# A change to a kernel

A Trainium2 kernel in raw Bass for eight cores. Each change is traced through the code before it is run; then its result is given, and at the end why.

## The inputs

From the reference program:

~~~python
kernel_name = 'mk_macaron_d1_jaxref_1024_4acb8f'
def setup_inputs(seed: int = 0):
    np.random.seed(seed)
    _w = jnp.asarray
    def _L0_attn_setup():
        import jax, jax.numpy as jnp
        import numpy as np
        N_HEADS = 16
        key = jax.random.key(seed)
        k1, k2 = jax.random.split(key)
        B, N, D = (2, 2048, 1024)
        hidden_states = jax.random.normal(k1, (B, N, D), dtype=jnp.float32)
        std = 0.02 / np.sqrt(2.0 * 24 * D)
        queries_weight = jax.random.normal(k2, (D, D), dtype=jnp.float32) * std
        return {'hidden_states': hidden_states, 'queries_weight': queries_weight}
    _L0_attn_in = _L0_attn_setup()
    def _L0_ffn_setup():
        import jax, jax.numpy as jnp
        import numpy as np
        B, N, D = (4, 2048, 1024)
        SPARSITY = 0.01
        key = jax.random.key(seed)
        k1, k2, k3 = jax.random.split(key, 3)
        x = jax.random.normal(k1, (B, N, D), dtype=jnp.float32)
        spatial = jax.random.normal(k2, (D, D), dtype=jnp.float32) * 0.02
        freq = jnp.fft.fft(spatial, axis=-1)
        k = int(D * SPARSITY)
        mag = jnp.abs(freq)
        kth = jax.lax.top_k(mag, k)[0][:, -1:]
        w_sparse = jnp.where(mag >= kth, freq, 0.0 + 0j)
        bias = jax.random.normal(k3, (D,), dtype=jnp.float32) * 0.01
        return {'x': x, 'w_freq_real': jnp.real(w_sparse).astype(jnp.float32), 'w_freq_imag': jnp.imag(w_sparse).astype(jnp.float32), 'bias': bias}
    _L0_ffn_in = _L0_ffn_setup()
    _d = {
        "L0_attn_hidden_states": _L0_attn_in["hidden_states"],
        "L0_attn_queries_weight": _L0_attn_in["queries_weight"],
        "L0_ffn_w_freq_real": _L0_ffn_in["w_freq_real"],
        "L0_ffn_w_freq_imag": _L0_ffn_in["w_freq_imag"],
        "L0_ffn_bias": _L0_ffn_in["bias"],
    }
    _x0 = _d["L0_attn_hidden_states"]
    _d["L0_attn_hidden_states"] = jax.random.normal(jax.random.fold_in(jax.random.key(seed), 1), (8, 4096, 1024), dtype=_x0.dtype)
    del _x0
    return _d
~~~

## The kernel

This version passes the check below. Parts that the changes do not touch are left out, as marked.

~~~python
import contextlib
import numpy as np
import concourse.bass as bass
import concourse.mybir as mybir
from concourse.bass_utils import run_bass_kernel_spmd
F32 = mybir.dt.float32
F16 = mybir.dt.float16
F32R = mybir.dt.float32r
BF16 = mybir.dt.bfloat16
AF = mybir.ActivationFunctionType
ALU = mybir.AluOpType
AX = mybir.AxisListType
D = 1024
T = 4096
NG = T // 128
NP = NG // 2
NH = 16
EPS = 1e-5
SPL = 128.0
SPH = 80.0
WS = 256.0
QK = 1.0 / 512.0
VS = 8.0
VA = (1.0 - 1.0 / (VS * VS)) ** 0.5
TINY = 1e-36
TS = 4096.0
NSLOT = 6
RING = [(1, 0), (1, 1)]
# ... lines 29 to 32 left out
RPOS = {item: i + 2 for i, item in enumerate(RING)}
BANKS = [0, 1, 4, 5, 2, 3, 6, 7]
GSLOT = {(0, 0): 0, (1, 0): 512, (1, 1): 1024, (0, 1): 1536}
def build_program():
    nc = bass.Bass("TRN2", target_bir_lowering=False)
    d_x = nc.dram_tensor("x", [T, D], F32, kind="ExternalInput")
    d_wq = nc.dram_tensor("wq", [D, D], F32, kind="ExternalInput")
    d_wra = nc.dram_tensor("wra", [512, D], F32, kind="ExternalInput")
    d_wrb = nc.dram_tensor("wrb", [512, D], F32, kind="ExternalInput")
    d_wia = nc.dram_tensor("wia", [512, D], F32, kind="ExternalInput")
    d_wib = nc.dram_tensor("wib", [512, D], F32, kind="ExternalInput")
    d_row0 = nc.dram_tensor("row0", [1, 2 * D], F32, kind="ExternalInput")
    d_bias = nc.dram_tensor("bias", [D], F32, kind="ExternalInput")
    d_tab = nc.dram_tensor("tab", [D, 1024], F16, kind="ExternalInput")
    d_mask = nc.dram_tensor("mask128", [128, 128], F32, kind="ExternalInput")
    d_id = nc.dram_tensor("ident", [128, 128], F32, kind="ExternalInput")
    d_out = nc.dram_tensor("out", [T, D], F32, kind="ExternalOutput")
    with contextlib.ExitStack() as S0:
        E0 = S0.enter_context
        with contextlib.ExitStack() as S2:
            ps_all = S2.enter_context(nc.psum_tensor("ps_all", [128, 4096], F32))
        ps_T = E0(nc.psum_tensor("ps_T", [128, 1024], F32))
        ps_A = [E0(nc.psum_tensor("ps_A0", [128, 1024], F32)),
                E0(nc.psum_tensor("ps_A1", [128, 1024], F32))]
        ps_S = E0(nc.psum_tensor("ps_S", [128, 512], F32))
        ps_B = E0(nc.psum_tensor("ps_B", [128, 512], F32))
        def sem(name):
            return E0(nc.semaphore(name))
# ... lines 61 to 98 left out
        m_mv = {k: sem("m_mv%d" % k) for k in (1, 2, 3)}
        m_ve = {k: sem("m_ve%d" % k) for k in (1, 2, 3)}
        m_rs = {k: sem("m_rs%d" % k) for k in (1, 2, 3)}
        m_n = {k: sem("m_n%d" % k) for k in (1, 2, 3)}
        m_b = {k: sem("m_b%d" % k) for k in (1, 3)}
        m_t = {k: sem("m_t%d" % k) for k in (1, 2, 3)}
        m_pu = {k: sem("m_pu%d" % k) for k in (1, 2, 3)}
# ... lines 106 to 125 left out
        s_ones = E0(nc.sbuf_tensor("s_ones", [128, 128], F32))
        smask = E0(nc.sbuf_tensor("smask", [128, 128], F32))
        sid = E0(nc.sbuf_tensor("sid", [128, 128], F32))
        gq = E0(nc.sbuf_tensor("gq", [128, 16], F32))
        sexp = E0(nc.sbuf_tensor("sexp", [128, 2], F32))
        snv = E0(nc.sbuf_tensor("snv", [128, 2], F32))
        scal = E0(nc.sbuf_tensor("scal", [128, 12], F32))
        bnst = {k: [E0(nc.sbuf_tensor("bnst%d%d" % (k, j), [128, 12], F32)) for j in range(2)]
                for k in (1, 2, 3)}
        mv = {k: [E0(nc.sbuf_tensor("mv%d%d" % (k, j), [128, 4], F32)) for j in range(2)]
              for k in (1, 2, 3)}
        rstd = {k: [E0(nc.sbuf_tensor("rstd%d%d" % (k, j), [128, 2], F32)) for j in range(2)]
                for k in (1, 2, 3)}
        with contextlib.ExitStack() as S1:
            E1 = S1.enter_context
            tst = E1(nc.sbuf_tensor("tst", [128, 8192], F16))
            fold = E1(nc.sbuf_tensor("fold", [128, 2048], F32))
            gf = E1(nc.sbuf_tensor("gf", [128, 2048], F32))
            tU = E1(nc.sbuf_tensor("tU", [128, 4096], F32R))
            tV = E1(nc.sbuf_tensor("tV", [128, 4096], F32R))
            gX = E1(nc.sbuf_tensor("gX", [128, 8192], F32R))
            gY = E1(nc.sbuf_tensor("gY", [128, 8192], F32R))
            with contextlib.ExitStack() as S4:
                row0 = S4.enter_context(nc.sbuf_tensor("row0_sb", [1, 2048], F32))
            uX = [E1(nc.sbuf_tensor("uX0", [128, 4096], F32R))]
            uY = [E1(nc.sbuf_tensor("uY0", [128, 4096], F32R))]
            with contextlib.ExitStack() as S4:
                E4 = S4.enter_context
                wst = [E4(nc.sbuf_tensor("wst0", [128, 4096], F32)),
                       E4(nc.sbuf_tensor("wst1", [128, 4096], F32))]
            uX.append(E1(nc.sbuf_tensor("uX1", [128, 4096], F32R)))
            uY.append(E1(nc.sbuf_tensor("uY1", [128, 4096], F32R)))
            junk = E1(nc.sbuf_tensor("junk", [128, 2048], F32))
        nA = [E0(nc.sbuf_tensor("nA%d" % j, [128, 1024], F32)) for j in range(2)]
        R = [E0(nc.sbuf_tensor("R%d" % j, [128, 1024], F32)) for j in range(2)]
        with contextlib.ExitStack() as S1:
            wqA = S1.enter_context(nc.sbuf_tensor("wqA", [128, 4096], F32))
        R += [E0(nc.sbuf_tensor("R%d" % j, [128, 1024], F32)) for j in range(2, NSLOT)]
        with contextlib.ExitStack() as S1:
            wqB = S1.enter_context(nc.sbuf_tensor("wqB", [128, 4096], F32))
        qU = E0(nc.sbuf_tensor("qU", [128, 2048], F16))
        qV = E0(nc.sbuf_tensor("qV", [128, 2048], F16))
        E0(nc.sbuf_tensor("pad5", [128, 1024], F32))
        qX = E0(nc.sbuf_tensor("qX", [128, 2048], F16))
        qY = E0(nc.sbuf_tensor("qY", [128, 2048], F16))
        sX = [E0(nc.sbuf_tensor("sX%d" % j, [128, 2048], F16)) for j in range(2)]
        sY = [E0(nc.sbuf_tensor("sY0", [128, 2048], F16))]
        with contextlib.ExitStack() as S1:
            vc = S1.enter_context(nc.sbuf_tensor("vc", [128, 1024], F32))
        sY.append(E0(nc.sbuf_tensor("sY1", [128, 2048], F16)))
        wMX = E0(nc.sbuf_tensor("wMX", [128, 8192], F16))
        with contextlib.ExitStack() as S1:
            vt = S1.enter_context(nc.sbuf_tensor("vt", [128, 2048], F32))
        vU = [E0(nc.sbuf_tensor("vU%d" % j, [128, 1024], F16)) for j in range(2)]
        vV = [E0(nc.sbuf_tensor("vV%d" % j, [128, 1024], F16)) for j in range(2)]
        sU = [E0(nc.sbuf_tensor("sU0", [128, 1024], F16))]
        sV = [E0(nc.sbuf_tensor("sV0", [128, 1024], F16))]
        wMY = E0(nc.sbuf_tensor("wMY", [128, 8192], F16))
        with contextlib.ExitStack() as S1:
            mst = [S1.enter_context(nc.sbuf_tensor("mst%d" % j, [128, 2048], F32))
                   for j in range(2)]
        sM = [E0(nc.sbuf_tensor("sM%d" % j, [128, 1024], F32)) for j in range(2)]
        n2 = [E0(nc.sbuf_tensor("n2%d" % j, [128, 1024], F32)) for j in range(2)]
        wQX = E0(nc.sbuf_tensor("wQX", [128, 8192], F16))
        sU.append(E0(nc.sbuf_tensor("sU1", [128, 1024], F16)))
        sV.append(E0(nc.sbuf_tensor("sV1", [128, 1024], F16)))
        E0(nc.sbuf_tensor("pad2", [128, 3072], F32))
        wQY = E0(nc.sbuf_tensor("wQY", [128, 8192], F16))
        pU = [E0(nc.sbuf_tensor("pU%d" % j, [128, 1024], F16)) for j in range(2)]
        E0(nc.sbuf_tensor("pad3", [128, 1024], F32))
        pV = [E0(nc.sbuf_tensor("pV%d" % j, [128, 1024], F16)) for j in range(2)]
        E0(nc.sbuf_tensor("pad4", [128, 1024], F32))
        pU.append(E0(nc.sbuf_tensor("pU2", [128, 1024], F16)))
        pV.append(E0(nc.sbuf_tensor("pV2", [128, 1024], F16)))
        sqj = E0(nc.sbuf_tensor("sqj", [128, 1024], F32))
        sbias = E0(nc.sbuf_tensor("sbias", [128, 1024], F32))
        block = E0(nc.Block())
        def tile128(buf, ob, j):
            return buf[:, 1024 * ob + 128 * j:1024 * ob + 128 * (j + 1)]
        def qbank(P, half):
            return 1 - half if P == NP - 1 else half
        def bank(i):
            return ps_all[:, 512 * i:512 * (i + 1)]
        def wqsrc(j):
            return (wqB if j < 4 else wqA)[:, 1024 * (j % 4):1024 * (j % 4 + 1)]
        def sc_(m, i):
            return scal[:, 6 * m + i:6 * m + i + 1]
        def sy_load(sy, g):
            sy.dma_start(R[g % NSLOT][:, :], d_x[128 * g:128 * (g + 1), :]
                         ).then_inc(m_dx[g % NSLOT], 16)
        @block.sync
        def _(sy):
            for t in range(4):
                if t >= 2:
                    sy.wait_ge(m_fold, 2 * (t - 1))
                for n, src_ in enumerate((d_wra, d_wrb, d_wia, d_wib)):
                    sy.dma_start(wst[t % 2][:, 1024 * n:1024 * (n + 1)],
                                 src_[128 * t:128 * (t + 1), :]
                                 ).then_inc((m_dwr if n < 2 else m_dwi)[t % 2], 16)
                if t == 0:
                    sy.dma_start(row0[:, :], d_row0.ap()).then_inc(m_drow, 16)
                sy.dma_start(tst[:, 2048 * t:2048 * (t + 1)].rearrange("p (n a) -> p n a", a=1024),
                             d_tab[256 * t:256 * (t + 1), :].rearrange("(n p) a -> p n a", p=128)
                             ).then_inc(m_dtab[t], 16)
            sy.dma_start(smask[:, :], d_mask.ap()).then_inc(m_dsm, 16)
            sy.dma_start(sid[:, :], d_id.ap()).then_inc(m_dsm, 16)
            sy.dma_start(sbias[:, :], d_bias.ap().unsqueeze(0).broadcast_to([128, D])
                         ).then_inc(m_dbias, 16)
            sy.wait_ge(m_tu, 4)
            sy.wait_ge(m_tv, 4)
            for g in range(2):
                sy_load(sy, g)
            sy.wait_ge(m_gx, 8)
            sy.wait_ge(m_gy, 8)
            sy.wait_ge(m_gq, 4)
            for h in range(2):
                for j in range(4):
                    if h:
                        sy.wait_ge(m_qq, j + 1)
                    r0 = 512 * h + 128 * j
                    sy.dma_start(wqA[:, 1024 * j:1024 * (j + 1)], d_wq[r0:r0 + 128, :]
                                 ).then_inc(m_dq[h], 16)
            sy.wait_ge(m_v, 4)
            for j in range(4):
                sy.dma_start(wqB[:, 1024 * j:1024 * (j + 1)], d_wq[128 * j:128 * (j + 1), :]
                             ).then_inc(m_dq[2], 16)
            sy.wait_ge(m_qx, 4)
            sy.wait_ge(m_qy, 4)
            for g in range(2, NSLOT):
                sy_load(sy, g)
            for g in range(NG - 1):
                sy.wait_ge(m_e[3], g + 1)
                sy.dma_start(d_out[128 * g:128 * (g + 1), :], R[g % NSLOT][:, :]
                             ).then_inc(m_do[g % NSLOT], 16)
                if g + NSLOT < NG:
                    sy.wait_ge(m_do[g % NSLOT], 16 * (g // NSLOT + 1))
                    sy_load(sy, g + NSLOT)
            for h in range(2):
                sy.wait_ge(m_eh, h + 1)
                sy.dma_start(d_out[128 * (NG - 1):T, 512 * h:512 * (h + 1)],
                             R[(NG - 1) % NSLOT][:, 512 * h:512 * (h + 1)]
                             ).then_inc(m_doh, 16)
            for s in range(NSLOT):
                sy.wait_ge(m_do[s], 16 * len(range(s, NG - 1, NSLOT)))
            sy.wait_ge(m_doh, 32)
            sy.wait_ge(m_dsm, 32)
            sy.wait_ge(m_dbias, 16)
        def gp_scales(gp, m, undo):
# ... lines 274 to 280 left out
            gp.tensor_scalar(sc_(m, 2), sc_(m, 0), WS * (SPH - 1.0), None,
                             op0=ALU.mult).then_inc(m_sc[m], 1)
            gp.tensor_scalar(sc_(m, 3), sc_(m, 0), WS * SPH, None,
                             op0=ALU.mult).then_inc(m_sc[m], 1)
            gp.tensor_scalar(sc_(m, 4), sc_(m, 1), undo / WS, None,
                             op0=ALU.mult).then_inc(m_sc[m], 1)
        def gp_rstd(gp, k, g):
            gp.wait_ge(m_mv[k], g + 1)
            if g >= 2:
                gp.wait_ge(m_n[k], g - 1)
            r2 = rstd[k][g % 2]
            if k == 1:
                gp.tensor_scalar(r2[:, 0:1], mv[k][g % 2][:, 1:2], EPS, None,
                                 op0=ALU.add).then_inc(m_ve[k], 1)
            else:
                vs2 = VS * VS if k == 2 else 1.0
                gp.tensor_scalar(r2[:, 0:1], mv[k][g % 2][:, 3:4], 1.0 / D / vs2, EPS / vs2,
                                 op0=ALU.mult, op1=ALU.add).then_inc(m_ve[k], 1)
            gp.wait_ge(m_ve[k], g + 1)
            gp.tensor_tensor(r2[:, 1:2], r2[:, 0:1], sexp[:, 0:1], op=ALU.pow).then_inc(m_rs[k], 1)
        def gp_bias(gp, k, g):
            r = R[g % NSLOT]
            gp.wait_ge(m_n[k], g + 1)
            gp.tensor_tensor(r[:, :], r[:, :], sbias[:, :], op=ALU.add).then_inc(m_b[k], 1)
        @block.gpsimd
        def _(gp):
            gp.memset(s_ones[:, :], 1.0).then_inc(m_ones, 1)
            gp.memset(sexp[:, 0:1], -0.5).then_inc(m_exp, 1)
            gp.memset(sexp[:, 1:2], 0.5).then_inc(m_exp, 1)
            gp.wait_ge(m_exp, 2)
            gp_rstd(gp, 1, 0)
            gp_rstd(gp, 1, 1)
            gp_scales(gp, 0, 0.5)
            gp.wait_ge(m_bh, 1)
            gp.wait_ge(m_my, 2)
            gp_bias(gp, 1, 0)
            gp.wait_ge(m_my, 4)
            gp_bias(gp, 1, 1)
            gp_scales(gp, 1, 1.0 / QK)
            gp.wait_ge(m_v, 4)
            for j in range(2):
                gp.memset(sU[j][:, :], 0.0).then_inc(m_sz, 1)
                gp.memset(sV[j][:, :], 0.0).then_inc(m_sz, 1)
            gp_rstd(gp, 2, 0)
            for P in range(NP):
                a, b, a1, b1, a2, b2 = [2 * P - 2 + i for i in range(6)]
                gp_rstd(gp, 2, b1)
                if P < NP - 1:
                    gp_rstd(gp, 1, a2)
                if P:
                    gp.wait_ge(m_n[2], b1 + 1)
                    gp_bias(gp, 3, b)
                if P < NP - 1:
                    gp_rstd(gp, 1, b2)
                    gp.wait_ge(m_n[1], b2 + 1)
                    gp_bias(gp, 1, a2)
                    gp_bias(gp, 1, b2)
                gp_rstd(gp, 3, a1)
                if P < NP - 1:
                    gp_rstd(gp, 2, a2)
                    gp.wait_ge(m_n[2], a2 + 1)
                gp_bias(gp, 3, a1)
                gp_rstd(gp, 3, b1)
            gp_bias(gp, 3, NG - 1)
        def pe_transpose(pe, k, g, src):
            pe.wait_ge(m_n[k], g + 1)
            for i in range(8):
                last = pe.matmul(ps_T[:, 128 * i:128 * (i + 1)], src[:, 128 * i:128 * (i + 1)],
                                 sid[:, :], is_transpose=True,
                                 start=(i % 4 == 0), stop=(i % 4 == 3))
            last.then_inc(m_t[k], 1)
        def pe_t_read(pe, k, g):
            pe.wait_ge(m_pu[k], g + 1)
            pe.wait_ge(m_pv[k], g + 1)
        def pe_ffn(pe, k, g, a, parts):
            i = RPOS[k, g] % 3
            for part in parts:
                if part == 0:
                    pe.wait_ge(m_pu[k], g + 1)
                if part == 4:
                    pe.wait_ge(m_pv[k], g + 1)
                plane, w = ((pU[i], wMX), (pV[i], wMY))[part // 4]
                for kb in range(2 * (part % 4), 2 * (part % 4) + 2):
                    for h in range(2):
                        last = pe.matmul(ps_A[a][:, 512 * h:512 * (h + 1)],
                                         plane[:, 128 * kb:128 * (kb + 1)],
                                         w[:, 1024 * kb + 512 * h:1024 * kb + 512 * (h + 1)],
                                         start=(part == 0 and kb == 0),
                                         stop=(part == 7 and kb == 7))
                if part == 7:
                    last.then_inc(m_f[k], 1)
        def pe_ffn_halves(pe, g, a):
            i = RPOS[3, g] % 3
            pe.wait_ge(m_pu[3], g + 1)
            for h in range(2):
                for n, (plane, w) in enumerate(((pU[i], wMX), (pV[i], wMY))):
                    if n == 1 and h == 0:
                        pe.wait_ge(m_pv[3], g + 1)
                    for kb in range(8):
                        last = pe.matmul(ps_A[a][:, 512 * h:512 * (h + 1)],
                                         plane[:, 128 * kb:128 * (kb + 1)],
                                         w[:, 1024 * kb + 512 * h:1024 * kb + 512 * (h + 1)],
                                         start=(n == 0 and kb == 0), stop=(n == 1 and kb == 7))
                last.then_inc(m_fh, 1)
        def pe_first(pe, g, blocks, opens, closes):
            i = RPOS[1, g] % 3
            if opens:
                pe.wait_ge(m_pu[1], g + 1)
            for n, (plane, w) in enumerate(((pU[i], wMX), (pV[i], wMY))):
                if opens and n:
# ... lines 391 to 400 left out
        def pe_query(pe, P, blocks):
            for ob in blocks:
                slot = ps_A[qbank(P, ob // 4)][:, 256 * (ob % 4):256 * (ob % 4 + 1)]
                for kb in range(8):
                    pe.matmul(slot, tile128(wQX, kb, ob), qU[:, 256 * kb:256 * (kb + 1)],
                              start=(kb == 0), stop=False)
                if P == 0 and ob == 0:
                    pe.wait_ge(m_pv[2], 2)
                    pe.wait_ge(m_qy, 8)
                for kb in range(8):
                    last = pe.matmul(slot, tile128(wQY, kb, ob), qV[:, 256 * kb:256 * (kb + 1)],
                                     start=False, stop=(kb == 7))
                if ob % 2:
                    last.then_inc(m_q, 1)
        def pe_score(pe, g, w):
            P, j = g // 2, g % 2
            dst = ps_T
            pe.wait_ge(m_px, 4 * P + 2 * w + 2)
            pe.wait_ge(m_py, 4 * P + 2 * w + 2)
            for p in range(4 * w, 4 * w + 4):
                t0 = 256 * p + 128 * j
                for n, (kk, qq) in enumerate(((qU, qX), (qV, qY))):
                    for half in range(2):
                        c0 = 512 * half + 128 * (p % 4)
                        rows = slice(64 * half, 64 * half + 64)
                        last = pe.matmul(dst[:, c0:c0 + 128], kk[rows, t0:t0 + 128],
                                         qq[rows, t0:t0 + 128],
                                         start=(p % 4 == 0 and n == 0), stop=(p % 4 == 3 and n == 1),
                                         tile_position=(64 * half, 0), skip_group_check=True)
            last.then_inc(m_s, 1)
# ... lines 431 to 474 left out
        def _(pe):
# ... lines 476 to 496 left out
            for at in range(4):
# ... lines 498 to 507 left out
                for i, (n, x, y) in enumerate(order):
                    if at == 2 and i == 2:
                        pe_t_read(pe, 1, 0)
                    if at == 3 and i == 3:
                        pe.wait_ge(m_vt, 6)
                        pe.wait_ge(m_qq, 8)
                        pe.matmul(ps_A[0][:, 0:8], s_ones[:, :], gq[:, 8:16], start=True,
                                  stop=True).then_inc(m_nm, 1)
                    if at == 0 and i < 2:
                        pe.wait_ge(m_ux, 8 + BANKS.index(n) + 1)
                        pe.wait_ge(m_uy, 8 + BANKS.index(n) + 1)
                    if at == 0 and i == 2:
# ... lines 520 to 523 left out
                        pe.matmul(ps_all[:, 3584:3588], s_ones[:, :], gq[:, 0:4], start=True,
                                  stop=True).then_inc(m_nm, 1)
                    b = bank(4 * (at % 2) + n)
                    for r in range(4 * y, 4 * y + 4):
# ... lines 528 to 549 left out
            for P in range(NP - 1):
# ... lines 551 to 563 left out
                    pe_ffn(pe, 3, b, 1, range(4))
                if P:
                    pe_t_read(pe, 2, b1)
                    pe_transpose(pe, 1, a2, nA[0])
                    pe_ffn(pe, 3, b, 1, range(4, 8))
                    pe.wait_ge(m_e[3], a + 1)
                else:
                    pe.wait_ge(m_pu[2], 2)
                    pe.wait_ge(m_qx, 8)
                    pe.wait_ge(m_e[1], 1)
                pe_query(pe, P, (0, 1))
                if P:
                    pe_t_read(pe, 1, a2)
                    pe_transpose(pe, 1, b2, nA[1])
                else:
                    pe_transpose(pe, 1, a2, nA[0])
                pe_query(pe, P, (2, 3))
                if P:
                    pe.wait_ge(m_e[3], b + 1)
                else:
                    pe_t_read(pe, 1, a2)
                    pe_transpose(pe, 1, b2, nA[1])
                    pe.wait_ge(m_e[1], b1 + 1)
                pe_query(pe, P, (4,))
                pe_t_read(pe, 1, b2)
                pe_score(pe, a1, 0)
                pe_query(pe, P, (5, 6))
                pe.wait_ge(m_ma, 4 * P + 1)
# ... lines 592 to 616 left out
            P = NP - 1
# ... lines 618 to 657 left out
            pe_ffn(pe, 3, a1, 0, range(4, 8))
            pe.wait_ge(m_e[3], NG - 2)
            pe_ffn_halves(pe, b1, 1)
        def sc_round(se, k, g):
            se.wait_ge(m_t[k], g + 1)
            if k == 2:
                t3 = ps_T[:, :].rearrange("p (f q) -> p f q", q=128)
                u3 = qU[:, :].rearrange("p (f q) -> p f q", q=256)
                q0 = 128 * (g % 2)
                if g >= 2:
                    se.wait_ge(m_q, 4 * (g // 2))
                    se.wait_ge(m_s, 4 * (g // 2))
                else:
                    se.wait_ge(m_qy, 6)
                se.activation(u3[:, :, q0:q0 + 128], t3, AF.Copy,
                              scale=1.0 / SPH).then_inc(m_pu[2], 1)
                if g >= 2:
                    se.wait_ge(m_o, 2 * (g - 1))
                se.activation(vU[g % 2][:, :], n2[g % 2][:, :], AF.Copy,
                              scale=VA / VS).then_inc(m_vu, 1)
                return
            i = RPOS[k, g]
            if i >= 5:
                kk, gg = RING[i - 5]
                se.wait_ge(m_f[kk], gg + 1)
            se.activation(pU[i % 3][:, :], ps_T[:, :], AF.Copy,
                          scale=1.0 / SPH).then_inc(m_pu[k], 1)
        def sc_query(se, P, b):
            se.wait_ge(m_q, 4 * P + b + 1)
            if P:
                se.wait_ge(m_o, 4 * P)
            se.activation(qX[:, 512 * b:512 * (b + 1)],
                          ps_A[qbank(P, b // 2)][:, 512 * (b % 2):512 * (b % 2 + 1)], AF.Copy,
                          scale=QK / VS * (SPH - 1.0)).then_inc(m_px, 1)
        def sc_score(se, g, w):
            n = 4 * (g // 2) + 2 * w + g % 2
            se.wait_ge(m_ma, n + 1)
            if g >= 2:
                se.wait_ge(m_o, 2 * (g - 1))
            se.activation(sX[g % 2][:, 1024 * w:1024 * (w + 1)], sM[n % 2][:, :], AF.Copy,
                          scale=VA / VS).then_inc(m_ax, 1)
        def sc_state(se, g):
            se.wait_ge(m_st, g + 1)
            if g:
                se.wait_ge(m_o, 2 * g)
            else:
                se.wait_ge(m_sz, 4)
            s4 = sU[(g + 1) % 2][:, :].rearrange("p (f h c) -> p f h c", h=2, c=64)
            for half in range(2):
                rows = slice(64 * half, 64 * half + 64)
                se.activation(s4[rows, :, half, :],
                              ps_S[rows, :].rearrange("p (f c) -> p f c", c=64),
                              AF.Copy, scale=1.0 / SPH).then_inc(m_su, 1)
        def sc_var(se, k, g):
            m = mv[k][g % 2]
            if g >= 2:
                se.wait_ge(m_n[k], g - 1)
            if k == 2:
                se.wait_ge(m_e[1], g + 1)
                se.activation(m[:, 2:3], m[:, 0:1], AF.Copy, scale=-1.0 / D).then_inc(m_mu[2], 1)
            else:
                se.wait_ge(m_e[2], 2 * g + 2)
# ... lines 720 to 722 left out
            se.activation(sqj[:, :], R[g % NSLOT][:, :], AF.Square, bias=m[:, 2:3],
                          accum_out=m[:, 3:4]).then_inc(m_mv[k], 1)
        def sc_table(se, t, plane):
            r0 = 4 * (t // 2) + t % 2
            dst, done = ((tU, m_tu), (tV, m_tv))[plane]
            se.wait_ge(m_dtab[t], 16)
            se.activation(dst[:, :].rearrange("p (r a) -> p r a", a=512)[:, r0:r0 + 3:2, :],
                          tst[:, 2048 * t:2048 * (t + 1)].rearrange(
                              "p (n a) -> p n a", a=1024)[:, :, 512 * plane:512 * (plane + 1)],
                          AF.Copy, scale=1.0 / TS).then_inc(done, 1)
        def sc_spec(se, t):
            for n, (sem_g, count) in enumerate(((m_gc, 2 * t + 2), (m_gs, 2 * t + 3))):
                se.wait_ge(sem_g, count)
                se.activation(gX[:, 2048 * t + 1024 * n:2048 * t + 1024 * (n + 1)],
                              gf[:, 1024 * n:1024 * (n + 1)], AF.Copy,
                              scale=SPL - 1.0).then_inc(m_gx, 1)
        def sc_specsum(se, t):
            if t:
                se.wait_ge(m_gq, t)
            se.activation(junk[:, :], gf[:, :], AF.Square,
                          accum_out=gq[:, t:t + 1]).then_inc(m_gq, 1)
        def sc_u(se, x, steps):
            for i in steps:
                b = BANKS[i]
                se.wait_ge(m_u, 8 * x + i + 1)
                if x:
                    se.wait_ge(m_fold, 8)
                else:
                    se.wait_ge(m_gs, 3)
                se.activation(uX[x][:, 512 * b:512 * (b + 1)], bank(b), AF.Copy,
                              scale=SPL - 1.0).then_inc(m_ux, 1)
        def sc_qsum(se, j):
            if j:
                se.wait_ge(m_qq, j)
            se.activation(junk[:, 1024:2048], wqA[:, 1024 * (j % 4):1024 * (j % 4 + 1)], AF.Square,
                          accum_out=gq[:, 8 + j:9 + j]).then_inc(m_qq, 1)
        @block.scalar
        def _(se):
# ... lines 761 to 811 left out
            for i, j in enumerate((4, 5, 6, 7, 0, 1, 2, 3)):
                if j == 0:
                    se.wait_ge(m_dq[2], 64)
                se.activation(wQX[:, 1024 * j:1024 * (j + 1)], wqsrc(j),
                              AF.Copy, scale=sc_(1, 2)).then_inc(m_qx, 1)
                if i == 5:
                    sc_var(se, 2, 0)
# ... lines 819 to 850 left out
        def ve_stats(ve, g):
            r, st = R[g % NSLOT], bnst[1][g % 2]
            ve.wait_ge(m_dx[g % NSLOT], 16 * (g // NSLOT + 1))
            for h in range(2):
                ve.bn_stats(st[:, 6 * h:6 * h + 6], r[:, 512 * h:512 * (h + 1)]
                            ).then_inc(m_bn[1], 1)
            ve.wait_ge(m_bn[1], 2 * g + 2)
            ve.bn_aggr(mv[1][g % 2][:, 0:2], st[:, :].rearrange("p (c s) -> p c s", s=6)
                       ).then_inc(m_mv[1], 1)
        def ve_norm(ve, k, g, dst):
            ve.wait_ge(m_mv[k], g + 1)
            ve.wait_ge(m_rs[k], g + 1)
            m = mv[k][g % 2]
            if k == 1:
                ve.tensor_scalar(dst[:, :], R[g % NSLOT][:, :], m[:, 0:1],
                                 rstd[k][g % 2][:, 1:2], op0=ALU.subtract,
                                 op1=ALU.mult).then_inc(m_n[k], 1)
            else:
                ve.tensor_scalar(dst[:, :], R[g % NSLOT][:, :], m[:, 2:3],
                                 rstd[k][g % 2][:, 1:2], op0=ALU.add,
                                 op1=ALU.mult).then_inc(m_n[k], 1)
        def ve_rest(ve, k, g):
            ve.wait_ge(m_pu[k], g + 1)
            if k == 2:
                q0 = 128 * (g % 2)
                t3 = ps_T[:, :].rearrange("p (f q) -> p f q", q=128)
                u3 = qU[:, :].rearrange("p (f q) -> p f q", q=256)
                v3 = qV[:, :].rearrange("p (f q) -> p f q", q=256)
                ve.scalar_tensor_tensor(v3[:, :, q0:q0 + 128],
                                        u3[:, :, q0:q0 + 128], 1.0 - SPH, t3,
                                        op0=ALU.mult, op1=ALU.add).then_inc(m_pv[2], 1)
                return
            i = RPOS[k, g] % 3
            ve.scalar_tensor_tensor(pV[i][:, :], pU[i][:, :], 1.0 - SPH,
                                    ps_T[:, :], op0=ALU.mult,
                                    op1=ALU.add).then_inc(m_pv[k], 1)
        def ve_value(ve, g):
            ve.wait_ge(m_vu, g + 1)
            if g >= 2:
                ve.wait_ge(m_o, 2 * (g - 1))
            ve.scalar_tensor_tensor(vV[g % 2][:, :], vU[g % 2][:, :], -VS * VA,
                                    n2[g % 2][:, :], op0=ALU.mult,
                                    op1=ALU.add).then_inc(m_vv, 1)
        def ve_ffn(ve, k, g, a):
            r = R[g % NSLOT]
            ve.wait_ge(m_b[k], g + 1)
            ve.wait_ge(m_f[k], g + 1)
            if k == 1:
                if g >= 2:
                    ve.wait_ge(m_mu[2], g - 1)
                ve.scalar_tensor_tensor(r[:, :], ps_A[a][:, :], sc_(0, 4), r[:, :], op0=ALU.mult,
                                        op1=ALU.add, accum_out=mv[2][g % 2][:, 0:1]
                                        ).then_inc(m_e[1], 1)
            else:
                ve.scalar_tensor_tensor(r[:, :], ps_A[a][:, :], sc_(0, 4), r[:, :], op0=ALU.mult,
                                        op1=ALU.add).then_inc(m_e[3], 1)
        def ve_query(ve, P, b):
            ve.wait_ge(m_px, 4 * P + b + 1)
            ve.scalar_tensor_tensor(qY[:, 512 * b:512 * (b + 1)],
                                    ps_A[qbank(P, b // 2)][:, 512 * (b % 2):512 * (b % 2 + 1)],
                                    QK / VS * SPH,
                                    qX[:, 512 * b:512 * (b + 1)], op0=ALU.mult,
                                    op1=ALU.subtract).then_inc(m_py, 1)
        def ve_mask(ve, g, w):
            src = ps_T
            n = 4 * (g // 2) + 2 * w + g % 2
            ve.wait_ge(m_s, n + 1)
            if n >= 2:
                ve.wait_ge(m_ax, n - 1)
                ve.wait_ge(m_ay, n - 1)
            ve.tensor_tensor(sM[n % 2][:, :].rearrange("p (h q) -> p h q", q=128),
                             src[:, :].rearrange("p (h q) -> p h q", q=128),
                             smask[:, :].unsqueeze(1).broadcast_to([128, 8, 128]),
                             op=ALU.mult).then_inc(m_ma, 1)
        def ve_score(ve, g, w):
            n = 4 * (g // 2) + 2 * w + g % 2
            ve.wait_ge(m_ma, n + 1)
            ve.wait_ge(m_ax, n + 1)
            ve.scalar_tensor_tensor(sY[g % 2][:, 1024 * w:1024 * (w + 1)],
                                    sX[g % 2][:, 1024 * w:1024 * (w + 1)], -VS * VA,
                                    sM[n % 2][:, :], op0=ALU.mult,
                                    op1=ALU.add).then_inc(m_ay, 1)
        def ve_state(ve, g):
            u4 = sU[(g + 1) % 2][:, :].rearrange("p (f h c) -> p f h c", h=2, c=64)
            v4 = sV[(g + 1) % 2][:, :].rearrange("p (f h c) -> p f h c", h=2, c=64)
            for half in range(2):
                rows = slice(64 * half, 64 * half + 64)
                ve.wait_ge(m_su, 2 * g + half + 1)
                ve.scalar_tensor_tensor(v4[rows, :, half, :], u4[rows, :, half, :], 1.0 - SPH,
                                        ps_S[rows, :].rearrange("p (f c) -> p f c", c=64),
                                        op0=ALU.mult, op1=ALU.add).then_inc(m_sv, 1)
        def ve_att(ve, g, w):
            r = R[g % NSLOT][:, 512 * w:512 * (w + 1)]
            ve.wait_ge(m_o, 2 * g + w + 1)
            if g >= 2:
                ve.wait_ge(m_mu[3], g - 1)
            ve.scalar_tensor_tensor(r, ps_B[:, :], sc_(1, 4), r, op0=ALU.mult,
                                    op1=ALU.add, accum_out=mv[3][g % 2][:, w:w + 1]
                                    ).then_inc(m_e[2], 1)
        def ve_wq(ve, i):
            j = (4, 5, 6, 7, 0, 1, 2, 3)[i]
            ve.wait_ge(m_dq[2] if j < 4 else m_dq[1], 64)
            ve.wait_ge(m_qx, i + 1)
            ve.scalar_tensor_tensor(wQY[:, 1024 * j:1024 * (j + 1)], wqsrc(j), sc_(1, 3),
                                    wQX[:, 1024 * j:1024 * (j + 1)],
                                    op0=ALU.mult, op1=ALU.subtract).then_inc(m_qy, 1)
        def ve_pairs(ve, t):
            w = wst[t % 2]
            f3 = fold[:, :].rearrange("p (h m c) -> p h m c", h=2, m=2)
            a3 = w[:, :].rearrange("p (n h c) -> p n h c", n=4, h=2)
            if t:
                ve.wait_ge(m_gs, 2 * t + 1)
            ve.wait_ge(m_dwr[t % 2], 32 * (t // 2 + 1))
            ve.tensor_tensor(f3[:, :, 0, :], a3[:, 0, :, :], a3[:, 1, :, :],
                             op=ALU.add).then_inc(m_fold, 1)
            ve.wait_ge(m_dwi[t % 2], 32 * (t // 2 + 1))
            ve.tensor_tensor(f3[:, :, 1, :], a3[:, 2, :, :], a3[:, 3, :, :],
                             op=ALU.subtract).then_inc(m_fold, 1)
# ... lines 969 to 988 left out
        def ve_grest(ve, t):
            for n in range(2):
                g0 = 2048 * t + 1024 * n
                ve.wait_ge(m_gx, 2 * t + n + 1)
                ve.scalar_tensor_tensor(gY[:, g0:g0 + 1024], gf[:, 1024 * n:1024 * (n + 1)], SPL,
                                        gX[:, g0:g0 + 1024].bitcast(F32),
                                        op0=ALU.mult, op1=ALU.subtract).then_inc(m_gy, 1)
        def ve_urest(ve, x, steps):
            for i in steps:
                b = BANKS[i]
                ve.wait_ge(m_ux, 8 * x + i + 1)
                ve.scalar_tensor_tensor(uY[x][:, 512 * b:512 * (b + 1)], bank(b), SPL,
                                        uX[x][:, 512 * b:512 * (b + 1)].bitcast(F32),
                                        op0=ALU.mult, op1=ALU.subtract).then_inc(m_uy, 1)
        @block.vector
        def _(ve):
# ... lines 1005 to 1026 left out
            for at in range(4):
# ... lines 1028 to 1047 left out
                ve.tensor_tensor(m2[:, 1024:2048], vt[:, 0:1024], vt[:, 1024:2048],
                                 op=ALU.subtract).then_inc(m_mf, 1)
                if at == 2:
                    ve.wait_ge(m_nm, 2)
                    ve.tensor_reduce(snv[:, 1:2], ps_A[0][:, 0:8], axis=AX.X,
                                     op=ALU.add).then_inc(m_nv, 1)
                for n in range(2):
# ... lines 1055 to 1058 left out
                    ve.scalar_tensor_tensor(wMY[:, 1024 * ab:1024 * (ab + 1)],
                                            m2[:, 1024 * n:1024 * (n + 1)], sc_(0, 3),
                                            wMX[:, 1024 * ab:1024 * (ab + 1)],
                                            op0=ALU.mult, op1=ALU.subtract).then_inc(m_my, 1)
            ve.wait_ge(m_dsm, 32)
            ve.wait_ge(m_sc[1], 6)
# ... lines 1065 to 1068 left out
            for P in range(NP):
                a, b, a1, b1, a2, b2 = [2 * P - 2 + i for i in range(6)]
                more = P < NP - 1
                if P:
# ... lines 1073 to 1075 left out
                    if more:
                        ve_stats(ve, a2)
                    ve.wait_ge(m_t[2], b + 1)
                    ve_norm(ve, 2, b1, n2[1])
                else:
# ... lines 1081 to 1094 left out
                        ve_rest(ve, 2, b1)
                    ve_ffn(ve, 3, a, 0)
                if more:
                    if P:
                        ve.wait_ge(m_t[3], a + 1)
                    else:
                        ve.wait_ge(m_t[1], 1)
                    ve_norm(ve, 1, a2, nA[0])
                if P and more:
                    ve_rest(ve, 2, b1)
                ve_value(ve, b1)
                if more:
                    ve_stats(ve, b2)
                    ve_rest(ve, 1, a2)
                    if P:
                        ve.wait_ge(m_t[3], b + 1)
                    else:
                        ve.wait_ge(m_t[1], 2)
                    ve_norm(ve, 1, b2, nA[1])
                    if P:
                        ve_ffn(ve, 3, b, 1)
                ve_query(ve, P, 0)
                if more:
                    ve_rest(ve, 1, b2)
# ... lines 1119 to 1132 left out
                if more:
                    ve_ffn(ve, 1, a2, 0)
                    ve_att(ve, b1, 0)
                    ve.wait_ge(m_t[1], a2 + 1)
                    ve_norm(ve, 3, a1, nA[0])
                    ve_state(ve, b1)
                    ve.wait_ge(m_t[2], a1 + 1)
                    ve_norm(ve, 2, a2, n2[0])
                    ve_att(ve, b1, 1)
                    ve_rest(ve, 3, a1)
                    ve.wait_ge(m_t[1], b2 + 1)
                    ve_norm(ve, 3, b1, nA[1])
                else:
                    ve_att(ve, b1, 0)
# ... lines 1147 to 1152 left out
            ve_ffn(ve, 3, NG - 2, 0)
            ve.wait_ge(m_b[3], NG)
            for h in range(2):
                r = R[(NG - 1) % NSLOT][:, 512 * h:512 * (h + 1)]
                ve.wait_ge(m_fh, h + 1)
                ve.scalar_tensor_tensor(r, ps_A[1][:, 512 * h:512 * (h + 1)], sc_(0, 4), r,
                                        op0=ALU.mult, op1=ALU.add).then_inc(m_eh, 1)
    return nc
_DFT_CACHE = {}
# ... lines 1162 to 1179 left out
def kernel(L0_attn_hidden_states, L0_attn_queries_weight,
# ... lines 1181 to 1198 left out
    shared = {
        "wq": wq, "bias": bias, "tab": cc["tab"], "mask128": cc["mask"], "ident": cc["ident"],
        "wra": np.ascontiguousarray(wra), "wrb": np.ascontiguousarray(wrb),
        "wia": np.ascontiguousarray(wia), "wib": np.ascontiguousarray(wib),
        "row0": np.ascontiguousarray(row0),
    }
    in_maps = []
    for b in range(8):
        in_maps.append({"x": np.ascontiguousarray(x[b]), **shared})
    res = run_bass_kernel_spmd(nc, in_maps, core_ids=list(range(8)))
    out = np.empty((8, T, D), dtype=np.float32)
    for b in range(8):
# ... lines 1211 to 1213 left out
~~~

## The check

Each version is built for the chip and then run in the instruction-level simulator with its race detector on. The run must end, and the outputs must be finite and agree with the reference within bounds. A version can fail by a data race, a semaphore race, a deadlock, NaN or inf, wrong values, a read of memory that it has not written, or a refusal by the build. The simulator fills memory that was never written with NaN and refuses most reads of bytes that still belong to an earlier tile.

## Change 1, to the kernel above

~~~diff
--- before.py
+++ after.py
@@ -36,6 +36,7 @@
 def build_program():
     nc = bass.Bass("TRN2", target_bir_lowering=False)
     d_x = nc.dram_tensor("x", [T, D], F32, kind="ExternalInput")
+    d_xt = nc.dram_tensor("xt", [T, D], F32, kind="ExternalInput")
     d_wq = nc.dram_tensor("wq", [D, D], F32, kind="ExternalInput")
     d_wra = nc.dram_tensor("wra", [512, D], F32, kind="ExternalInput")
     d_wrb = nc.dram_tensor("wrb", [512, D], F32, kind="ExternalInput")
@@ -99,6 +100,10 @@
         m_mv = {k: sem("m_mv%d" % k) for k in (1, 2, 3)}
         m_ve = {k: sem("m_ve%d" % k) for k in (1, 2, 3)}
         m_rs = {k: sem("m_rs%d" % k) for k in (1, 2, 3)}
+        m_dt = [sem("m_dt%d" % i) for i in range(2)]
+        m_dg = sem("m_dg")
+        m_rb = sem("m_rb")
+        m_xr = sem("m_xr")
         m_n = {k: sem("m_n%d" % k) for k in (1, 2, 3)}
         m_b = {k: sem("m_b%d" % k) for k in (1, 3)}
         m_t = {k: sem("m_t%d" % k) for k in (1, 2, 3)}
@@ -136,6 +141,7 @@
               for k in (1, 2, 3)}
         rstd = {k: [E0(nc.sbuf_tensor("rstd%d%d" % (k, j), [128, 2], F32)) for j in range(2)]
                 for k in (1, 2, 3)}
+        dg = E0(nc.sbuf_tensor("dg", [128, 256], F32))
         with contextlib.ExitStack() as S1:
             E1 = S1.enter_context
             tst = E1(nc.sbuf_tensor("tst", [128, 8192], F16))
@@ -189,7 +195,8 @@
         wQX = E0(nc.sbuf_tensor("wQX", [128, 8192], F16))
         sU.append(E0(nc.sbuf_tensor("sU1", [128, 1024], F16)))
         sV.append(E0(nc.sbuf_tensor("sV1", [128, 1024], F16)))
-        E0(nc.sbuf_tensor("pad2", [128, 3072], F32))
+        xT = [E0(nc.sbuf_tensor("xT%d" % j, [128, 1024], F32)) for j in range(2)]
+        E0(nc.sbuf_tensor("pad2", [128, 1024], F32))
         wQY = E0(nc.sbuf_tensor("wQY", [128, 8192], F16))
         pU = [E0(nc.sbuf_tensor("pU%d" % j, [128, 1024], F16)) for j in range(2)]
         E0(nc.sbuf_tensor("pad3", [128, 1024], F32))
@@ -213,6 +220,8 @@
         def sy_load(sy, g):
             sy.dma_start(R[g % NSLOT][:, :], d_x[128 * g:128 * (g + 1), :]
                          ).then_inc(m_dx[g % NSLOT], 16)
+        def sy_xt(sy, g):
+            sy.dma_start(xT[g % 2][:, :], d_xt[128 * g:128 * (g + 1), :]).then_inc(m_dt[g % 2], 16)
         @block.sync
         def _(sy):
             for t in range(4):
@@ -253,7 +262,12 @@
             sy.wait_ge(m_qy, 4)
             for g in range(2, NSLOT):
                 sy_load(sy, g)
+                if g < 4:
+                    sy_xt(sy, g)
             for g in range(NG - 1):
+                if g >= 2 and g + 2 < NG:
+                    sy.wait_ge(m_xr, g - 1)
+                    sy_xt(sy, g + 2)
                 sy.wait_ge(m_e[3], g + 1)
                 sy.dma_start(d_out[128 * g:128 * (g + 1), :], R[g % NSLOT][:, :]
                              ).then_inc(m_do[g % NSLOT], 16)
@@ -349,6 +363,12 @@
                                  sid[:, :], is_transpose=True,
                                  start=(i % 4 == 0), stop=(i % 4 == 3))
             last.then_inc(m_t[k], 1)
+        def pe_spread(pe, g):
+            pe.wait_ge(m_dg, 2 * (g - 1))
+            pe.matmul(ps_T[:, 0:256], s_ones[:, :], dg[:, :], start=True,
+                      stop=True).then_inc(m_rb, 1)
+        def pe_spread_read(pe, g):
+            pe.wait_ge(m_n[1], g + 1)
         def pe_t_read(pe, k, g):
             pe.wait_ge(m_pu[k], g + 1)
             pe.wait_ge(m_pv[k], g + 1)
@@ -564,7 +584,7 @@
                     pe_ffn(pe, 3, b, 1, range(4))
                 if P:
                     pe_t_read(pe, 2, b1)
-                    pe_transpose(pe, 1, a2, nA[0])
+                    pe_spread(pe, a2)
                     pe_ffn(pe, 3, b, 1, range(4, 8))
                     pe.wait_ge(m_e[3], a + 1)
                 else:
@@ -573,19 +593,19 @@
                     pe.wait_ge(m_e[1], 1)
                 pe_query(pe, P, (0, 1))
                 if P:
-                    pe_t_read(pe, 1, a2)
-                    pe_transpose(pe, 1, b2, nA[1])
+                    pe_spread_read(pe, a2)
+                    pe_spread(pe, b2)
                 else:
-                    pe_transpose(pe, 1, a2, nA[0])
+                    pe_spread(pe, a2)
                 pe_query(pe, P, (2, 3))
                 if P:
                     pe.wait_ge(m_e[3], b + 1)
                 else:
-                    pe_t_read(pe, 1, a2)
-                    pe_transpose(pe, 1, b2, nA[1])
+                    pe_spread_read(pe, a2)
+                    pe_spread(pe, b2)
                     pe.wait_ge(m_e[1], b1 + 1)
                 pe_query(pe, P, (4,))
-                pe_t_read(pe, 1, b2)
+                pe_spread_read(pe, b2)
                 pe_score(pe, a1, 0)
                 pe_query(pe, P, (5, 6))
                 pe.wait_ge(m_ma, 4 * P + 1)
@@ -659,7 +679,8 @@
             pe.wait_ge(m_e[3], NG - 2)
             pe_ffn_halves(pe, b1, 1)
         def sc_round(se, k, g):
-            se.wait_ge(m_t[k], g + 1)
+            direct = k == 1 and g >= 2
+            se.wait_ge(m_n[1] if direct else m_t[k], g + 1)
             if k == 2:
                 t3 = ps_T[:, :].rearrange("p (f q) -> p f q", q=128)
                 u3 = qU[:, :].rearrange("p (f q) -> p f q", q=256)
@@ -680,7 +701,8 @@
             if i >= 5:
                 kk, gg = RING[i - 5]
                 se.wait_ge(m_f[kk], gg + 1)
-            se.activation(pU[i % 3][:, :], ps_T[:, :], AF.Copy,
+            src = nA[g % 2] if direct else ps_T
+            se.activation(pU[i % 3][:, :], src[:, :], AF.Copy,
                           scale=1.0 / SPH).then_inc(m_pu[k], 1)
         def sc_query(se, P, b):
             se.wait_ge(m_q, 4 * P + b + 1)
@@ -869,6 +891,25 @@
                 ve.tensor_scalar(dst[:, :], R[g % NSLOT][:, :], m[:, 2:3],
                                  rstd[k][g % 2][:, 1:2], op0=ALU.add,
                                  op1=ALU.mult).then_inc(m_n[k], 1)
+        def ve_diag(ve, g):
+            m, r = mv[1][g % 2], rstd[1][g % 2]
+            ve.wait_ge(m_mv[1], g + 1)
+            ve.wait_ge(m_rs[1], g + 1)
+            if g > 2:
+                ve.wait_ge(m_rb, g - 2)
+            ve.tensor_scalar(dg[:, 0:128], sid[:, :], r[:, 1:2], None,
+                             op0=ALU.mult).then_inc(m_dg, 1)
+            ve.tensor_scalar(dg[:, 128:256], sid[:, :], r[:, 1:2], m[:, 0:1],
+                             op0=ALU.mult, op1=ALU.mult).then_inc(m_dg, 1)
+        def ve_normt(ve, g):
+            dst = nA[g % 2][:, :].rearrange("p (k q) -> p k q", q=128)
+            x3 = xT[g % 2][:, :].rearrange("p (k q) -> p k q", q=128)
+            ve.wait_ge(m_rb, g - 1)
+            ve.wait_ge(m_dt[g % 2], 16 * (g // 2))
+            ve.tensor_tensor(dst, x3, ps_T[:, 0:128].unsqueeze(1).broadcast_to([128, 8, 128]),
+                             op=ALU.mult).then_inc(m_xr, 1)
+            ve.tensor_tensor(dst, dst, ps_T[:, 128:256].unsqueeze(1).broadcast_to([128, 8, 128]),
+                             op=ALU.subtract).then_inc(m_n[1], 1)
         def ve_rest(ve, k, g):
             ve.wait_ge(m_pu[k], g + 1)
             if k == 2:
@@ -881,8 +922,9 @@
                                         op0=ALU.mult, op1=ALU.add).then_inc(m_pv[2], 1)
                 return
             i = RPOS[k, g] % 3
+            src = nA[g % 2] if k == 1 and g >= 2 else ps_T
             ve.scalar_tensor_tensor(pV[i][:, :], pU[i][:, :], 1.0 - SPH,
-                                    ps_T[:, :], op0=ALU.mult,
+                                    src[:, :], op0=ALU.mult,
                                     op1=ALU.add).then_inc(m_pv[k], 1)
         def ve_value(ve, g):
             ve.wait_ge(m_vu, g + 1)
@@ -1095,24 +1137,26 @@
                         ve_rest(ve, 2, b1)
                     ve_ffn(ve, 3, a, 0)
                 if more:
+                    ve_diag(ve, a2)
+                if P and more:
+                    ve_rest(ve, 2, b1)
+                if more:
                     if P:
                         ve.wait_ge(m_t[3], a + 1)
                     else:
                         ve.wait_ge(m_t[1], 1)
-                    ve_norm(ve, 1, a2, nA[0])
-                if P and more:
-                    ve_rest(ve, 2, b1)
+                    ve_normt(ve, a2)
                 ve_value(ve, b1)
                 if more:
                     ve_stats(ve, b2)
                     ve_rest(ve, 1, a2)
+                    ve_diag(ve, b2)
                     if P:
+                        ve_ffn(ve, 3, b, 1)
                         ve.wait_ge(m_t[3], b + 1)
                     else:
                         ve.wait_ge(m_t[1], 2)
-                    ve_norm(ve, 1, b2, nA[1])
-                    if P:
-                        ve_ffn(ve, 3, b, 1)
+                    ve_normt(ve, b2)
                 ve_query(ve, P, 0)
                 if more:
                     ve_rest(ve, 1, b2)
@@ -1133,14 +1177,14 @@
                 if more:
                     ve_ffn(ve, 1, a2, 0)
                     ve_att(ve, b1, 0)
-                    ve.wait_ge(m_t[1], a2 + 1)
+                    ve.wait_ge(m_pu[1], a2 + 1)
                     ve_norm(ve, 3, a1, nA[0])
                     ve_state(ve, b1)
                     ve.wait_ge(m_t[2], a1 + 1)
                     ve_norm(ve, 2, a2, n2[0])
                     ve_att(ve, b1, 1)
                     ve_rest(ve, 3, a1)
-                    ve.wait_ge(m_t[1], b2 + 1)
+                    ve.wait_ge(m_pu[1], b2 + 1)
                     ve_norm(ve, 3, b1, nA[1])
                 else:
                     ve_att(ve, b1, 0)
@@ -1204,7 +1248,9 @@
     }
     in_maps = []
     for b in range(8):
-        in_maps.append({"x": np.ascontiguousarray(x[b]), **shared})
+        xt = x[b].reshape(NG, 128, 8, 128).transpose(0, 3, 2, 1).reshape(T, D)
+        in_maps.append({"x": np.ascontiguousarray(x[b]), "xt": np.ascontiguousarray(xt),
+                        **shared})
     res = run_bass_kernel_spmd(nc, in_maps, core_ids=list(range(8)))
     out = np.empty((8, T, D), dtype=np.float32)
     for b in range(8):
~~~

### Trace

1. Hunks in order.
- `d_xt`: a new DRAM input, [4096,1024].
- Semaphores `m_dt[2]`, `m_dg`, `m_rb`, `m_xr`.
- `dg` [128,256] F32 in SBUF, placed before the S1 overlay.
- `xT[0..1]` take 2048 of pad2's 3072 columns.
- `sy_xt` loads `xT[g % 2]`. Groups 2 and 3 load up front, and group g+2 loads inside the store loop.
- `pe_spread` writes `ps_T[:, 0:256]` from `s_ones` and `dg`, and `pe_spread_read` waits on `m_n[1]`. They replace the k=1 transposes in the main loop.
- `sc_round` and `ve_rest` read `nA` when k=1 and g>=2.
- `ve_diag` and `ve_normt` replace `ve_norm(1)`. `ve_ffn(ve, 3, b, 1)` moves ahead of the second norm.
- `ve_norm(3)` waits on `m_pu[1]` instead of `m_t[1]`.
- The host builds `xt`.

2. Space. xT 2x1024 plus pad2 1024 equals the old 3072, so later offsets move only by dg's 1024 bytes. From the S1 base, the persistent buffers end at 204 KiB (208896 B) and the S1 overlays at 200 KiB. Add 1536 B for the three 128x128 tables, about 960 B for the small tensors rounded to 32 B, and 1024 B for dg: 212416 B. About 208 KiB (212992 B) is usable, so the printed tensors fit. Anything allocated in the left-out lines is not counted.

3. Which setup buffer lies under xT? It sits at 148 to 156 KiB from the S1 base, and uY0 spans 144 to 160. `sy_xt` comes after `sy.wait_ge(m_v, 4)` and the `m_qx`/`m_qy` waits. By its count, `m_v` at 4 marks the end of the spectral phase, though the increment is in left-out lines. No fault is visible here.

4. Values. `dg` holds diag(rstd) and diag(rstd*mean). Ones.T @ dg puts rstd_q in column q of every partition. `xt` row 128*g+p, column 128*k+q holds x[token q, feature 128k+p], which is the layout the transposes gave. x*rstd - mean*rstd is the intended number. Each vector instruction takes only one tensor from PSUM (`ps_T`), which is legal.

5. `dg` and `ps_T` ordering. The diag for g=2 raises `m_dg` to 2, and `pe_spread(2)` waits for 2*(2-1)=2. The diag for g=3 waits `m_rb >= 1`, so PE has finished reading. `pe_spread(3)` waits for 4 and follows `pe_spread_read(2)`, i.e. `m_n[1] >= 3`. `pe_score` follows `pe_spread_read(b2)`. These counts close.

6. `ve_normt`, first trip P=0, g=2. The first instruction writes all 1024 columns of `nA[0]`: `ve.tensor_tensor(dst, x3, ... op=ALU.mult).then_inc(m_xr, 1)`. The next reads the same bytes: `ve.tensor_tensor(dst, dst, ... op=ALU.subtract).then_inc(m_n[1], 1)`. Is there a wait between them? `m_xr` is awaited only by sync (`sy.wait_ge(m_xr, g - 1)`), and Vector itself never waits on it. The Trainium skill's VectorE page states that the pipeline drain between two vector instructions does not make a same-engine read-after-write safe: the tail of the writer's tile can be read stale without a semaphore.

7. Could queue order excuse this? The printed code puts a wait on Vector's own completion wherever it reads its own fresh output. `ve_stats` has `ve.wait_ge(m_bn[1], 2 * g + 2)` before `bn_aggr`, and `ve_score` has `ve.wait_ge(m_ma, n + 1)` before reading `sM`. ScalarE even waits `m_gq` before overwriting `junk`. No such line stands between the two `tensor_tensor`s. The access is an unordered read of `nA[g % 2]`, plus an unordered write over it, for every g from 2 on. It first occurs in trip P=0.

8. Other readers of nA. ACT's `sc_round` waits `m_n[1] >= g+1`. `ve_rest` waits `m_pu[1]`, which follows from that. The k=3 overwrite waits `m_pu[1] >= a2 + 1`, and the vector read in `ve_rest` is covered through `m_pv[1]`: PE waits for it before it raises `m_f[1]`, which Vector awaits in `ve_ffn(ve, 1, a2, 0)` ahead of the overwrite. The earlier k=3 contents are protected by the kept `m_t[3]` waits.

9. Loading of xT. For g=2, `m_dt[0] >= 16` is met by the up-front load, and g=3 likewise with `m_dt[1]`. In trip P=1 (a=0, b=1, a2=4, b2=5), `ve_normt(4)` waits `m_dt[0] >= 32`, which needs `sy_xt(4)`. When is that issued? In store iteration g=2, after iterations 0 and 1 end. Iteration 1 waits `m_e[3] >= 2`, which is raised by `ve_ffn(ve, 3, b, 1)` with b=1.

10. Where is that on Vector? In trip P=1 the order is `ve_ffn(3, 0, 0)`, diag(4), `ve_rest(2, 3)`, `ve_normt(4)`, `ve_value`, stats, `ve_rest(1, 4)`, diag(5), then `ve_ffn(3, 1, 1)`. So Vector blocks in `ve_normt(4)` for a DMA that sync issues only after a later Vector instruction. `m_e[3]` stays at 1 and `m_dt[0]` at 16. This is a cycle between sync and Vector, certain in trip P=1. The `m_xr` wait itself is not at fault: 1 suffices, and group 2 gave it.

11. Remaining places. `m_xr` is incremented by the instruction that reads xT, so a reload cannot overwrite it early. `gp_rstd(1, g)` waits `m_n[1] >= g-1`, so rstd is not replaced before diag reads it.

12. Weighing. Two faults stand. The missing wait between the two writes of `nA` is met in trip P=0, on every schedule, and the race detector is on. The sync/Vector cycle is met only in trip P=1, after the first has already happened. The forecast is a data race on `nA[0]` between the multiply and the subtract in `ve_normt`, with a hang as the next candidate if same-engine order were accepted.

Verdict before the run: it fails with a data race (chance of passing: 2 in 100).

### Result

The version failed with a data race.

~~~text
RaceCondition: Single-core race (core 0)
READ(nA0) without proper synchronization with prior op WRITE(nA0) which is DVE instruction #106, but this READ is only synchronized with DVE instructions through #105.
Prior Instruction I-12175 : DVE TensorTensor out=[dt.float32@nA0_set:[[1024, 128], [1, 1024]]] in=[dt.float32@xT0_set:[[1024, 128], [1, 1024]], dt.float32@ps_T_set:[[1024, 128], [0, 8], [1, 128]]] op=AluOpType.mult  update:S[m_xr]++1
Current Instruction I-12176 : DVE TensorTensor out=[dt.float32@nA0_set:[[1024, 128], [1, 1024]]] in=[dt.float32@nA0_set:[[1024, 128], [1, 1024]], dt.float32@ps_T_set+128:[[1024, 128], [0, 8], [1, 128]]] op=AluOpType.subtract  update:S[m_n1]++1
~~~

## Trying a fix

Step 6 holds: DVE #106 is the multiply raising `m_xr`, while I-12176 reads `nA0` ordered only through #105. A Vector wait for `m_xr` at g - 1 is needed. Steps 9 and 10 also hold: `sy_xt(4)` must precede sync's wait for `m_e[3]` at 2.

~~~diff
--- before.py
+++ after.py
@@ -266,7 +266,7 @@
                     sy_xt(sy, g)
             for g in range(NG - 1):
-                if g >= 2 and g + 2 < NG:
-                    sy.wait_ge(m_xr, g - 1)
-                    sy_xt(sy, g + 2)
+                if g + 4 < NG:
+                    sy.wait_ge(m_xr, g + 1)
+                    sy_xt(sy, g + 4)
                 sy.wait_ge(m_e[3], g + 1)
                 sy.dma_start(d_out[128 * g:128 * (g + 1), :], R[g % NSLOT][:, :]
@@ -909,4 +909,5 @@
             ve.tensor_tensor(dst, x3, ps_T[:, 0:128].unsqueeze(1).broadcast_to([128, 8, 128]),
                              op=ALU.mult).then_inc(m_xr, 1)
+            ve.wait_ge(m_xr, g - 1)
             ve.tensor_tensor(dst, dst, ps_T[:, 128:256].unsqueeze(1).broadcast_to([128, 8, 128]),
                              op=ALU.subtract).then_inc(m_n[1], 1)
~~~

Group g's multiply brings `m_xr` to g - 1, so the new wait orders the in-place subtract. Store iteration g now loads group g + 4 after group g + 2's multiply, which belongs to the trip before `m_e[3]` reaches g + 1; iteration 27 loads group 31. That opens the cycle, and no buffer is added. Left-out waits on `m_t[1]` or a left-out Scalar order could still hang, which is the smaller likelihood. Chance of passing: 82 in 100.

The patched version passed the check.

The pass shows that both hunks together meet the check; the patched version was not run on a chip. It cures the race by ordering the multiply before the subtract. It also removes the cycle of steps 9 and 10, though no run showed that hang or tested either hunk alone. The direct `xt` path stays whole. The forecast's worry over left-out waits did not come true.

## Why change 1 failed

The rule comes from the message and from the Trainium skill's VectorE page: a same-engine read-after-write needs a wait or an explicit drain, because the automatic drain between two operations does not make the data visible. The earlier kernel never formed the pair, since `ve_norm` subtracts and multiplies in one `tensor_scalar`.

On a chip the pair is unsafe by that page, but its measured cases are a `[P,1]` scalar operand and a read of a tile's tail. Whether this full-length stream would read stale values is not run.

The trace in hindsight. The forecast was right. Step 6 decided it.

Step 7 is false in "a wait on Vector's own completion wherever it reads its own fresh output": `ve_value` reads `n2` written by `ve_norm` behind `m_vu`, which ScalarE raises. The conclusion survives.

Steps 9 and 10 hold on recount, but that hang was not run. The patched version lacks the cycle: `sy_xt(4)` goes out at g=0 once `m_xr` is 1.

Step 3 rested on left-out `m_v` increments. The pass shows no fault there in the simulator only.

To carry over. When one Vector instruction is split into two that pass a value through the same SBUF buffer, check that, before the second reads, Vector waits on the first one's completion count or on a count that is raised only after that completion, or that an explicit drain of Vector stands between them. An increment awaited only by another queue does not order the pair unless a signal that follows that wait comes back to Vector, from that queue or through further engines, and Vector waits for the signal.
